# A change to a kernel

A Trainium2 kernel in raw Bass. Each change is traced through the code before it is run; then its result is given, and at the end why.

## The inputs

From the reference program:

~~~python
kernel_name = 'mk_cond_resid_d4_seqx_r8_2f5918'
~~~

The reference program's inputs, by name, type and shape:

~~~text
x: float32 [32, 32, 256]
itok_Bx257_0_4111: int32 [32, 257]
itok_B_37_3939: int32 [32]
itok_B_1_198: int32 [32]
itok_B_0_7: int32 [32]
fside_8xS_0: float32 [8, 32]
L0_cond_Wq: float32 [256, 256]
L0_cond_Wk: float32 [128, 256]
L0_cond_Wv: float32 [128, 256]
L0_cond_Wo: float32 [256, 256]
L0_cond_q_norm_scale: float32 [32]
L0_cond_k_norm_scale: float32 [32]
L0_cond_k_blocks: float32 [4112, 4, 16, 32]
L0_cond_v_blocks: float32 [4112, 4, 16, 32]
L1_cond_weights: float32 [200, 32, 32]
L2_cond_weights: float32 [8, 32, 32]
L3_cond_Wg: float32 [256, 1024]
L3_cond_Wu: float32 [256, 1024]
L3_cond_Wd: float32 [1024, 256]
L3_cond_Ag: float32 [8, 256, 16]
L3_cond_Bg: float32 [8, 16, 1024]
L3_cond_Au: float32 [8, 256, 16]
L3_cond_Bu: float32 [8, 16, 1024]
L3_cond_Ad: float32 [8, 1024, 16]
L3_cond_Bd: float32 [8, 16, 256]
~~~

## The kernel

This version passes the check below. Parts that the changes do not touch are left out, as marked.

~~~python
from contextlib import ExitStack
import concourse.bass as bass
import numpy as np
from concourse import mybir
F32 = mybir.dt.float32
F16 = mybir.dt.float16
F32R = mybir.dt.float32r
I32 = mybir.dt.int32
ALU = mybir.AluOpType
ACT = mybir.ActivationFunctionType
AX = mybir.AxisListType
P = 128
B, T, D = 32, 32, 256
H, G, HD = 8, 4, 32
GS = H // G
HALF = HD // 2
BLOCK, WINDOW = 16, 128
# ... lines 18 to 20 left out
NG = B // GB
NPAIR = NG // 2
KD = D // P
SPAN = WINDOW + T
OLD = 9
SLOTS = 11
WIDTH = SLOTS * BLOCK
BT = 8
NT = B // BT
BK = BT * OLD
BP = BT * SLOTS
BACK = WINDOW // BLOCK
WS = 3
NW = B * WS
# ... lines 35 to 47 left out
BIG = 2.0 ** 100
TWO_PI = 2.0 * np.pi
PI_PARTS = (6.28125, 0.0019350051879882812, 3.019915981956753e-07)
MAGIC = 1.5 * 2.0 ** 23
# ... lines 52 to 58 left out
C128, C128_N = layout([("ident", P), ("pair", 2), ("sample", GB), ("eye", T), ("tok", 1), ("adapter", 1),
                       ("freq", HALF), ("hide", SPAN), ("posbig", SPAN)])
C96, C96_N = layout([("off", BLOCK), ("wslot", 1), ("wrow", 1),
                     ("later", NW)])
C32, C32_N = layout([("tile", NT), ("eighth", BT), ("spread_writer", NW), ("four", NG), ("eye32", B),
                     ("spread_four", P), ("group", GB * NG), ("own", WIDTH)])
def tables():
# ... lines 66 to 72 left out
    put(a, C128, "ident", np.eye(P))
    put(a, C128, "hide", np.where((i > t) & (i <= WINDOW + t), 0.0, -BIG))
    put(a, C128, "posbig", i * BIG)
# ... lines 76 to 78 left out
    put(a, C128, "tok", t)
    put(a, C128, "adapter", p[:, None] // RANK)
    half = np.arange(HALF, dtype=np.float32) / np.float32(HALF)
    put(a, C128, "freq", (np.float32(1.0) / np.power(np.float32(THETA), half))[None, :])
    w = np.arange(NW)
    b = np.zeros((NW, C96_N), np.float32)
# ... lines 85 to 89 left out
    put(b, C96, "later", w[:, None] > w[None, :])
    put(c, C32, "eighth", s % BT == np.arange(BT)[None, :])
    put(c, C32, "tile", s // BT == np.arange(NT)[None, :])
    put(c, C32, "spread_writer", s == (w // WS)[None, :])
    put(c, C32, "four", s // GB == np.arange(NG)[None, :])
    put(c, C32, "eye32", np.eye(B))
# ... lines 96 to 98 left out
    j, o = np.arange(WIDTH)[None, :] // BLOCK, np.arange(WIDTH)[None, :] % BLOCK
# ... lines 100 to 121 left out
     "up2", ("pt0", 0), ("pt1", 0), ("split", "g1"), "gate3", ("pv", 0), ("split", "u1"), "up3", ("wo", 0), ("use", "g1"), "gate4", ("mix", 0),
     ("gather", 0), ("load", 3), ("use", "u1"), "up4", ("split", "d0"), "gate5", "up5", ("kt", 1), ("split", "d1"),
     "gate6", "up6", ("scores", 1), ("mask", 2), "gate7", ("den", 1), ("split", "ad"), "up7", ("xt", 0), ("xf", 0),
     ("use", "d0"), ("use", "d1"), "down00", "down01", ("split", "bd"), ("pt0", 1), "down10", ("pt1", 1), "down11",
     ("use", "ad"), "down_lora0", ("pv", 1), ("gather", 1), "down_lora1", ("wo", 1), "tail0", ("mix", 1), "tail1",
     ("xt", 1), ("use", "bd"), "tail2", ("xf", 1)])
SPLITS = ("a", "g0", "b0", "u0", "b1", "g1", "u1", "d0", "d1", "ad", "bd")
SUMS = 6
KHALF = NG // 2
VK_BANKS = (1, 2, 3, 4)
Q_BANKS = (5, 6, 1, 2)
QT_BANKS = (3, 4, 5, 6)
MIX_BANKS = ((1, 1), (0, 2))
SMALL = {"slots": (0, 0, NT), "writer": (0, 4, 8), "later": (0, 8, 24), "pos": (7, 0, NG), "lens": (7, 32, 64), "subj": (0, 64, 96),
         "scale": (0, 96, 224), "rows": (0, 224, 224 + WIDTH), "place": (0, 400, 400 + B + NG), "bias": (0, 440, 448),
         "qscale": (0, 448, 512)}
def build(nc, x, table, lens, cond, subj, side, Wq, Wk, Wv, Wo, qs, ks, kb, vb, w1, w2,
          Wg, Wu, Wd, Ag, Bg, Au, Bu, Ad, Bd, c128, c96, c32, out):
    ctx = ExitStack()
    with ctx:
        def sb(name, shape, dt=F32):
            return ctx.enter_context(nc.sbuf_tensor(name, shape, dt))
        def share(*layers):
            sizes, made = [], []
            for layer in layers:
                with ExitStack() as inner:
                    made.append([inner.enter_context(nc.sbuf_tensor(name, shape, dt)) for name, shape, dt in layer])
                sizes.append(sum(-(-int(np.prod(shape[1:])) * (2 if dt == F16 else 4) // 32) * 8
                                 for _, shape, dt in layer))
            sb(f"place_of_{layers[0][0][0]}", [P, max(sizes)])
            return made
        def sem(name):
            return ctx.enter_context(nc.semaphore(name))
        table_rows = nc.dram_tensor("table_rows", (2 * TILE_ROWS + NEW_ROWS, KV), F32, kind="Internal").ap()
        mix_rows = nc.dram_tensor("mix_rows", (2, B, T * T), F32, kind="Internal").ap()
        k128 = sb("k128", [P, C128_N])
        k96 = sb("k96", [NW, C96_N])
        k32 = sb("k32", [B, C32_N])
        ones = sb("ones", [P, P])
        primer = sb("primer", [P, 1])
        def c1(name):
            return k128[:, C128[name][0]:C128[name][1]]
        def c9(name):
            return k96[:, C96[name][0]:C96[name][1]]
        def c3(name):
            return k32[:, C32[name][0]:C32[name][1]]
        ident = c1("ident")
        (gu_raw,), (gu_low,) = share([("gu_raw", [P, 2 * KD, FF], F32)], [("gu_low", [P, 2 * KD, FF], F32R)])
        (b_raw,), (b_low,) = share([("b_raw", [NR, 2 * FF], F32)], [("b_low", [NR, 2 * FF], F32R)])
        (sq0, sq1), (ad_raw,), (ad_low,) = share(
            [("sq0", [P, KHALF * KH], F32), ("sq1", [P, KHALF * KH], F32)],
            [("ad_raw", [P, NF * NR], F32)], [("ad_low", [P, NF * NR], F32R)])
        (a_raw,), (a_low,) = share([("a_raw", [P, 2 * KD * NR], F32)], [("a_low", [P, 2 * KD * NR], F32R)])
        (first_bd, second_bd), (d_raw,), (d_low,) = share(
            [("first_bd", [P, NG, P], F32), ("second_bd", [P, NG, P], F32)],
            [("d_raw", [P, NF * D], F32)], [("d_low", [P, NF * D], F32R)])
        (bd_raw,), (bd_low,) = share([("bd_raw", [NR, D], F32)], [("bd_low", [NR, D], F32R)])
        gu_high = sb("gu_high", [P, 2 * KD, FF], F32R)
        (mix_raw,), (first_t,), (d_high,) = share(
            [("mix_raw", [B, 2, T * T], F32)], [("first_t", [P, NG, P], F32)], [("d_high", [P, NF * D], F32R)])
        (wq_raw, wk_raw, wv_raw, w_vkq), (b_high,) = share(
            [("wq_raw", [P, 2, D], F32), ("wk_raw", [P, D], F32), ("wv_raw", [P, D], F32),
             ("w_vkq", [P, KD, 512], F32)],
            [("b_high", [NR, 2 * FF], F32R)])
        (wo_raw,), (ad_high,) = share([("wo_raw", [P, 2, GS, G * HD], F32)], [("ad_high", [P, NF * NR], F32R)])
        a_high = sb("a_high", [P, 2 * KD * NR], F32R)
        bd_high = sb("bd_high", [NR, D], F32R)
        w_o = sb("w_o", [P, GS, D])
# ... lines 190 to 194 left out
        gate_k, up_k, half_d = slice(0, KD), slice(KD, 2 * KD), NF * D // 2
        WEIGHTS = {"a": thirds((a_raw, a_high, a_low), slice(0, 2 * KD * NR)),
# ... lines 197 to 201 left out
                   "bd": thirds((bd_raw, bd_high, bd_low), slice(0, D))}
# ... lines 203 to 214 left out
        blk = sb("blk", [B, SLOTS])
        own_blk = sb("own_blk", [B, SLOTS, BT])
        wblk = sb("wblk", [B, B, WS])
        four_len = sb("four_len", [B, NG])
        diag_len = sb("diag_len", [B, B])
# ... lines 220 to 223 left out
        thresh = sb("thresh", [P, B])
        xs = sb("xs", [P, NG, D])
# ... lines 226 to 229 left out
        (q_cos,), (mask1, p_near1, prob_near1, o_t1), (h_low,) = share(
            [("q_cos", [P, NG, H * HD], F32)],
            [("mask1", [P, GB, SPAN], F32), ("p_near1", [P, 2 * P], F32), ("prob_near1", [P, 2, GB, T], F32),
             ("o_t1", [P, GS, GB, T], F32)],
# ... lines 234 to 241 left out
        q_bd = sb("q_bd", [P, NG, GB, 2, GS, T])
        blk_i = sb("blk_i", [BP, NT], I32)
        wblk_f = sb("wblk_f", [NW, 1])
        k_raw = early[:, 0:BELEMS]
        v_raw = early[:, BELEMS:2 * BELEMS]
        wr_off = sb("wr_off", [NW, 1])
        wr_d = sb("wr_d", [NW, BLOCK])
        wr_e = sb("wr_e", [NW, BLOCK])
        wr_f = sb("wr_f", [NW, BLOCK])
        written = sb("written", [NW, BLOCK])
        writes = sb("writes", [NW, BLOCK], F16)
        alive = sb("alive", [NW, BLOCK], F16)
        blk_diag = sb("blk_diag", [B, SLOTS, B])
        later_same = sb("later_same", [NW, NW], F16)
        same = sb("same", [NW, SLOTS, NT, BT], F16)
        moved_by = sb("moved_by", [B, WIDTH])
        rows = sb("rows", [B, WIDTH])
# ... lines 259 to 263 left out
        bias = sb("bias", [P, NG])
# ... lines 265 to 274 left out
        o_t = (sb("o_t0", [P, GS, GB, T]), o_t1)
# ... lines 276 to 285 left out
        ((angle, turn, rest, trig, rope_c, rope_s, k_sin0, k_sin1, q_spread),
         (low_raw, low_high, lowd_raw, lowd_high, th0, th1, th2, gs0, gs1),
         (low_low, _, lowd_low)) = share(
            [("angle", [P, NG, HALF], F32), ("turn", [P, NG, HALF], F32), ("rest", [P, 2, NG, HALF], F32),
             ("trig", [P, 2, NG, HALF], F32), ("rope_c", [P, 2, NG, HD], F32), ("rope_s", [P, 2, NG, HD], F32),
             ("k_sin0", [P, KHALF, KH], F32), ("k_sin1", [P, KHALF, KH], F32),
             ("q_spread", [P, GS, 2, NG, GB, 2], F32)],
# ... lines 293 to 304 left out
        psum = ctx.enter_context(nc.psum_tensor("bank", [P, 8, 512], F32))
        bank = [psum[:, n, :] for n in range(8)]
# ... lines 307 to 309 left out
        k128_in = sem("k128_in")
# ... lines 311 to 314 left out
        x_in = [sem(f"x_in{half}") for half in range(2)]
        wvk_in = sem("wvk_in")
        wq_in = sem("wq_in")
        wo_in = sem("wo_in")
        w_in = {name: sem(f"w_in_{name}") for name in SPLITS}
        high_ready = sem("high_ready")
        split_ready = sem("split_ready")
        ones_set = sem("ones_set")
        zero_set = sem("zero_set")
# ... lines 324 to 329 stand in the diff
        v_in = sem("v_in")
        k_out = [sem(f"k_out{t}") for t in range(NT)]
        v_out = [sem(f"v_out{t}") for t in range(NT)]
        new_out = sem("new_out")
        xt_psum = sem("xt_psum")
        xt_ready = sem("xt_ready")
        w_psum = sem("w_psum")
        w_ready = sem("w_ready")
        arg_ready = sem("arg_ready")
# ... lines 339 to 356 left out
        later_ready = sem("later_ready")
        later_psum = sem("later_psum")
        alive_ready = sem("alive_ready")
        bdiag_ready = sem("bdiag_ready")
        brow_psum = sem("brow_psum")
        same_ready = sem("same_ready")
# ... lines 363 to 365 left out
        place_ready = sem("place_ready")
# ... lines 367 to 371 left out
        vector_order = sem("vector_order")
# ... lines 373 to 422 left out
        def over(ap, axis, n):
            ap = ap.unsqueeze(axis)
            shape = list(ap.shape)
            shape[axis] = n
            return ap.broadcast_to(shape)
        LOW_BANKS, HIGH_BANKS = bank[0:4], bank[4:8]
        def turned(r, b):
            return b[1 + 2 * r][:, 0:2 * P]
        def heads(b):
            lo = 0 if b is LOW_BANKS else 4
            return psum[:, lo:lo + 4, 0:2 * T].rearrange("p s (h t) -> p s h t", h=GS)
        def small(name, rows=P):
            at = SMALL[name]
            return psum[0:rows, at[0], at[1]:at[2]]
        blk_rows = psum[0:NW, 7, 0:NT * BP]
        wblk_rows = psum[0:NW, 7, NT * BP:NT * BP + NW]
        later_writes = small("later", NW)
        FFN_BANKS = bank[4:8]
# ... lines 441 to 443 left out
        def _(sp):
            sp.dma_start(len_i[:, 0:1], lens.rearrange("(b o) -> b o", o=1)).then_inc(lens_in, 16)
            sp.dma_start(k96[:, :], c96).then_inc(k96_in, 16)
            sp.dma_start(k128[:, 0:C128["hide"][0]], c128[:, 0:C128["hide"][0]]).then_inc(k128_in, 16)
# ... lines 448 to 452 left out
            for a in range(2):
                for h in range(GS):
                    sp.dma_start(wo_raw[:, a, h, :].rearrange("p (g d) -> p g d", g=G),
                                 Wo[a * P:(a + 1) * P, :].rearrange("p (g h d) -> p g h d", g=G, h=GS)[:, :, h, :]
                                 ).then_inc(wo_in, 16)
# ... lines 458 to 513 left out
            for t in range(2, NT):
# ... lines 515 to 528 left out
        def _(pool):
            pool.memset(ones[:, :], 1.0).then_inc(ones_set, 1)
# ... lines 531 to 547 left out
            def prepare(n, r):
                t = n // 2
                pool.wait_ge(place_ready, 1)
# ... lines 551 to 563 left out
            def normalise(n, r):
                for half in range(2):
# ... lines 566 to 568 left out
                    scale = rden[r][:, 4 * half:4 * half + 4]
                    pool.tensor_tensor(v, v, over(scale, 2, P), ALU.mult).then_inc(prob_ready, 1)
                    pool.tensor_tensor(prob_near[twin(n)][:, :, s, :].rearrange("p c s i -> p s c i"),
                                       prob[twin(n)][:, s, :, P:SPAN],
                                       over(scale.rearrange("p (s c) -> p s c", c=2), 3, T),
                                       ALU.mult).then_inc(prob_ready, 1)
# ... lines 575 to 591 left out
        def _(act):
            act.dma_start(tab_i[:, :], table).then_inc(tab_in, 16)
            act.dma_start(k32[:, :], c32).then_inc(k32_in, 16)
            act.dma_start(xs[:, 0:4, :], x[0:16, :, :].rearrange("(g s) t d -> (s t) g d", s=GB)).then_inc(x_in[0], 16)
            for n, s in enumerate((ks, qs)):
                act.dma_start(scale_in_row[:, n, :], s.rearrange("(o d) -> o d", o=1)).then_inc(scale_in, 16)
            act.dma_start(subj_i[:, :], subj.rearrange("(b o) -> b o", o=1)).then_inc(subj_in, 16)
            act.dma_start(cond_i[:, :], cond.rearrange("(b o) -> b o", o=1)).then_inc(cond_in, 16)
            def take_xt(half, k):
                act.wait_ge(xt_psum, 2 * half + k + 1)
                act.copy(x_t[:, k, 4 * half:4 * half + 4, :].rearrange("p g t -> p (g t)"),
                         bank[1 + 2 * half + k][:, :]).then_inc(xt_ready, 1)
            act.wait_ge(ones_set, 1)
            act.activation(primer[:, :], ones[:, 0:1], ACT.Sin)
            act.wait_ge(w_psum, 1)
            act.copy(w_vkq[:, :, 0:KV], bank[5][:, :].rearrange("p (k c) -> p k c", k=KD)).then_inc(w_ready, 1)
            for half in range(2):
                for k in range(KD):
                    take_xt(half, k)
# ... lines 611 to 616 stand in the diff
                n = 2 * i % KHALF
                act.activation(sq[i // 2][:, n * KH:(n + 2) * KH].rearrange("p (t c) -> p t c", c=KH), src[:, :, KH:KV],
                               ACT.Square).then_inc(sq_ready, 1)
                act.copy(new_kv[:, 2 * i:2 * i + 2, KH:KV], src[:, :, 0:KH]).then_inc(v_ready, 1)
            def square_q(i):
                act.wait_ge(q_psum, i + 1)
                act.wait_ge(ssum_ready, i + 1)
                act.activation(sq[i % 2][:, :], bank[Q_BANKS[i]][:, :], ACT.Square).then_inc(sq_ready, 1)
            def root(at, lo, hi):
                act.wait_ge(meansq_ready, at)
                act.activation(rms[:, lo:hi], meansq[:, lo:hi], ACT.Sqrt).then_inc(rms_ready, 1)
            def take_qt(i):
                act.wait_ge(qt_psum, i + 1)
                src = bank[QT_BANKS[i]][:, :].rearrange("p (n s c) -> p (n s) c", n=2, s=GB)
                for c in range(2):
                    last = act.mul(q_bd[:, 2 * i:2 * i + 2, :, c, :, :].rearrange("p n s h t -> p (n s) (h t)"), src,
                                   c1("pair")[:, c:c + 1])
                last.then_inc(qt_ready, 1)
            for i in range(4):
                take_vk(i)
            root(1, 0, KHALF * G)
            act.wait_ge(w_psum, 2)
            for h in range(GS):
# ... lines 640 to 647 stand in the diff
            act.wait_ge(bias_psum, 1)
            act.copy(bias[:, :], small("bias")).then_inc(bias_ready, 1)
            take_qt(0)
            root(3, NG * G, NG * (G + H))
            act.activation(primer[:, :], ones[:, 0:1], ACT.Exp)
            for i in range(1, NPAIR):
                take_qt(i)
            def attention(stage, n, r, b, pair):
                first = isinstance(pair, int) and pair == 0
                if stage == "kt":
                    if n == 1:
                        return
                    act.wait_ge(kt_psum, n + 1)
                    act.copy(k_t[twin(n)][:, :, 0:P], b[0][:, :].rearrange("p (s i) -> p s i", s=GB)).then_inc(far_kt_ready, 1)
                elif stage == "scores":
                    for half in range(2):
                        act.wait_ge(ntop_ready, 2 * n + half + 1)
                        for j in range(4 * half, 4 * half + 4):
                            v = prob[twin(n)][:, j // 2, j % 2, :]
                            last = act.activation(v, v, ACT.Exp, bias=ntop[r][:, j:j + 1], scale=qscale[:, n, j:j + 1],
# ... lines 668 to 675 left out
                elif stage == "mix":
                    act.wait_ge(mix_psum, n + 1)
                    act.wait_ge(bias_ready, 1)
                    act.activation(xs[:, n, :], b[2][:, 0:D], ACT.Identity, bias=bias[:, n:n + 1]).then_inc(x3_ready, 1)
# ... lines 680 to 689 left out
            def ffn(piece, m):
# ... lines 691 to 693 left out
                if piece.startswith("up"):
                    f = int(piece[2:])
                    act.wait_ge(gu_psum, NF * m + f + 1)
                    act.activation(th[f % 3][:, :], FFN_BANKS[f % 3][:, 0:PAIR_TOK], ACT.Tanh,
                                   scale=0.5).then_inc(tanh_ready, 1)
# ... lines 699 to 705 left out
            def steps(order, m, pair):
                first_pair = order is START_ORDER
                for step in order:
# ... lines 709 to 712 left out
                    elif step[0] == "prod":
                        act.wait_ge(mixer_psum, step[1] + 1)
                        act.copy(mixer[:, 4 * step[1]:4 * step[1] + 4, :].rearrange("p g c -> p (g c)"),
                                 bank[MIX_BANKS[step[1]][1]][:, :]).then_inc(mixer_ready, 1)
# ... lines 717 to 726 left out
        def _(dve):
            count = [0]
            def then(ins):
                count[0] += 1
                ins.then_inc(vector_order, 1)
                dve.wait_ge(vector_order, count[0])
# ... lines 733 to 737 left out
            then(dve.tensor_scalar(len_i[:, 1:2], len_i[:, 0:1], BLOCK - 1, None, ALU.bitwise_and))
            then(dve.tensor_copy(len_f[:, 0:2], len_i[:, 0:2]))
            dve.wait_ge(k32_in, 16)
            dve.tensor_scalar(four_len[:, :], c3("four"), len_f[:, 0:1], None, ALU.mult)
            dve.tensor_scalar(diag_len[:, :], c3("eye32"), len_f[:, 0:1], None, ALU.mult).then_inc(pos_ready, 1)
            dve.wait_ge(tab_in, 16)
            then(dve.tensor_copy(tab_f[:, BACK:BACK + NBLK], tab_i[:, :]))
            width = SLOTS + 255
            for k in range(7, -1, -1):
                width -= 1 << k
                then(dve.copy_predicated(tab_f[:, 0:width], over(bits[:, 4 + k], 1, width),
                                         tab_f[:, 1 << k:width + (1 << k)]))
            then(dve.tensor_copy(blk[:, :], tab_f[:, 0:SLOTS]))
# ... lines 751 to 756 stand in the diff
            dve.wait_ge(k96_in, 16)
            then(dve.tensor_tensor(wr_off[:, :], c9("wslot"), small("writer", NW)[:, 3:4], ALU.subtract))
            then(dve.tensor_scalar(wr_d[:, :], c9("off"), wr_off[:, 0:1], None, ALU.add))
            then(dve.tensor_scalar(wr_e[:, :], wr_d[:, :], c9("wrow"), None, ALU.add))
            then(dve.scalar_tensor_tensor(wr_f[:, :], wr_d[:, :], 0.0, wr_e[:, :], ALU.is_ge, ALU.mult))
            then(dve.scalar_tensor_tensor(written[:, :], wr_d[:, :], float(T - 1), wr_f[:, :], ALU.is_le, ALU.mult))
# ... lines 763 to 788 stand in the diff
            dve.tensor_scalar(scale_row[:, 1, :, HALF:HD], scale_row[:, 0, :, 0:HALF], -1.0, None, ALU.mult)
# ... lines 790 to 798 stand in the diff
                    last = dve.tensor_tensor(dst[:, n, :, :].rearrange("p g (a f) -> p g a f", a=2),
                                             over(trig[:, t, :, :], 2, 2),
                                             over(scale.rearrange("p (a f) -> p a f", a=2), 1, NG), ALU.mult)
                then(last)
            dve.wait_ge(scale_psum, 1)
            dve.wait_ge(sin_ready, 1)
            dve.tensor_scalar(adapt[:, :], small("subj"), c1("adapter"), None, ALU.is_equal)
            rope_table(0)
            def products(dst_s, dst_c, src, n, groups, nh):
                for a in range(2):
                    mine, other = slice(a * HALF, (a + 1) * HALF), slice((1 - a) * HALF, (2 - a) * HALF)
                    dve.tensor_tensor(dst_s[:, :, :, mine], src[:, :, :, other], over(rope_s[:, n, groups, mine], 2, nh),
                                      ALU.mult)
                return dve.tensor_tensor(dst_c, src, over(rope_c[:, n, groups, :], 2, nh), ALU.mult)
            def by_head(ap, nh):
                return ap.rearrange("p t (h d) -> p t h d", h=nh)
            def k_products(i):
                dve.wait_ge(v_ready, i + 1)
                n = slice(2 * i % KHALF, 2 * i % KHALF + 2)
                products(by_head(k_sin[i // 2][:, n, :], G), by_head(k_cos[i // 2][:, n, :], G),
                         by_head(bank[VK_BANKS[i]][:, :].rearrange("p (t c) -> p t c", t=2)[:, :, KH:KV], G), 0,
                         slice(2 * i, 2 * i + 2), G).then_inc(k_used, 1)
            def sum_squares(j, upto, lo):
                dve.wait_ge(sq_ready, upto)
                dve.tensor_reduce(ssum[:, lo:lo + 16], sq[j % 2][:, :].rearrange("p (a d) -> p a d", d=HD), AX.X, ALU.add
                                  ).then_inc(ssum_ready, 1)
            def mean_squares(upto, lo, hi):
                dve.wait_ge(ssum_ready, upto)
                dve.tensor_scalar(meansq[:, lo:hi], ssum[:, lo:hi], 1.0 / HD, EPS, ALU.mult, ALU.add
                                  ).then_inc(meansq_ready, 1)
            def k_finish(j):
                lo, hi = 16 * j, 16 * (j + 1)
                sum_squares(j, 2 * j + 2, lo)
                mean_squares(j + 1, lo, hi)
                dve.wait_ge(k_used, 2 * j + 2)
                k3 = k_sin[j][:, :, :].rearrange("p t c -> p (t c)")
                then(dve.tensor_tensor(k3, k3, k_cos[j][:, :, :].rearrange("p t c -> p (t c)"), ALU.add))
                dve.wait_ge(rms_ready, j + 1)
                then(dve.reciprocal(rstd[:, lo:hi], rms[:, lo:hi]))
                dve.tensor_tensor(by_head(new_kv[:, 4 * j:4 * j + 4, 0:KH], G), by_head(k_sin[j][:, :, :], G),
# ... lines 839 to 847 stand in the diff
            dve.wait_ge(mix_in, 32)
            dve.tensor_scalar(mix_raw[:, :, ::T + 1], mix_raw[:, :, ::T + 1], 1.0, None, ALU.add).then_inc(mix_eye, 1)
            dve.wait_ge(rows_psum, 1)
            won, own = small("rows", B), c3("own")
            then(dve.scalar_tensor_tensor(moved_by[:, :], won, float(TILE_ROWS - 1), own, ALU.add, ALU.subtract))
            then(dve.scalar_tensor_tensor(moved_by[:, :], won, 0.0, moved_by[:, :], ALU.is_gt, ALU.mult))
            then(dve.tensor_tensor(rows[:, :], moved_by[:, :], own, ALU.add))
            width = WIDTH
            for k in (3, 2, 1, 0):
                width -= 1 << k
                last = dve.copy_predicated(rows[:, 0:width], over(bits[:, k], 1, width), rows[:, 1 << k:width + (1 << k)])
# ... lines 859 to 864 stand in the diff
                sum_squares(i, 4 + i + 1, NG * G + 16 * i)
            def q_rotate(i):
                dve.wait_ge(q_psum, NPAIR)
                groups = slice(2 * i, 2 * i + 2)
                products(by_head(q_sin[:, groups, :], H), by_head(q_cos[:, groups, :], H),
                         by_head(bank[Q_BANKS[i]][:, :].rearrange("p (t c) -> p t c", t=2), H), 1, groups, H
                         ).then_inc(q_used, 1)
            def q_products(i):
                q_sums(i)
# ... lines 874 to 881 left out
            then(dve.reciprocal(rstd[:, q_at], rms[:, q_at]))
            q_rstd = rstd[:, q_at].rearrange("p (n h c e) -> p n h c e", h=GS, c=2, e=2)
            for c in range(2):
                for h in range(GS):
                    last = dve.tensor_tensor(q_spread[:, h, :, :, :, c].rearrange("p e n s -> p n s e"),
                                             over(q_rstd[:, :, h, c, :], 2, GB),
                                             over(over(c1("sample"), 1, NG), 3, 2), ALU.mult)
            last.then_inc(spread_ready, 1)
            dve.wait_ge(qscale_psum, 1)
            dve.tensor_scalar(qscale[:, :, :].rearrange("p n j -> p (n j)"), small("qscale"), SCALE, None, ALU.mult
# ... lines 892 to 895 left out
            def make_mask(n):
                if n == 1:
                    dve.wait_ge(qt_psum, NPAIR)
                for s in range(GB):
                    last = dve.scalar_tensor_tensor(mask[twin(n)][:, s, :], c1("posbig"), thresh[:, GB * n + s:GB * n + s + 1],
                                                    c1("hide"), ALU.subtract, ALU.min)
                last.then_inc(mask_ready, 1)
            def attention(stage, n, r, b, pair):
# ... lines 904 to 911 left out
                elif stage == "scores":
                    dve.wait_ge(mask_ready, n + 1)
                    for half in range(2):
                        dve.wait_ge(scores_psum, 2 * n + half + 1)
                        dve.nop(nofuse=True)
                        for j in range(4 * half, 4 * half + 4):
                            s = (j // 2) % 2
                            last = dve.tensor_tensor_reduce(
                                prob[twin(n)][:, j // 2, j % 2, :], b[(2, 0)[half] + j % 2][:, s * SPAN:(s + 1) * SPAN],
                                mask[twin(n)][:, j // 2, :], 1.0, -3.0e38, ALU.add, ALU.max, top[r][:, j:j + 1])
# ... lines 922 to 924 left out
                        dve.scalar_tensor_tensor(ntop[r][:, q], top[r][:, q], -1.0, qscale[:, n, q], ALU.mult, ALU.mult
# ... lines 926 to 937 left out
                elif stage == "wo":
                    dve.wait_ge(wo_psum, n + 1)
                    dve.tensor_tensor(xs[:, n, :], b[0][:, 0:D], xs[:, n, :], ALU.add).then_inc(x1_ready, 1)
# ... lines 941 to 948 left out
            def h_whole(m, f):
# ... lines 950 to 952 left out
                dve.scalar_tensor_tensor(gs[f % 2][:, :], th[f % 3][:, :], 1.0, b[:, 0:PAIR_TOK], ALU.add,
                                         ALU.mult).then_inc(gs_ready, 1)
                dve.wait_ge(gs_ready, at)
                dve.scalar_tensor_tensor(hf[f % 2][:, :], b[:, PAIR_TOK:], 0.5, gs[f % 2][:, :], ALU.mult,
                                         ALU.mult).then_inc(hf_ready, 1)
            def ffn(piece, m):
                if piece == "adapt":
                    dve.wait_ge(low_psum, m + 1)
                    for a in range(2):
                        last = dve.tensor_tensor(
                            low_raw[:, a * PAIR_TOK:(a + 1) * PAIR_TOK].rearrange("p (s t) -> p s t", t=T),
                            FFN_BANKS[3][:, a * PAIR_TOK:(a + 1) * PAIR_TOK].rearrange("p (s t) -> p s t", t=T),
                            over(adapt[:, 2 * GB * m:2 * GB * m + 2 * GB], 2, T), ALU.mult)
# ... lines 966 to 976 left out
                elif piece == "down_lora1":
                    dve.wait_ge(lowd_psum, m + 1)
                    dve.tensor_tensor(lowd_raw[:, :].rearrange("p (s t) -> p s t", t=T),
                                      FFN_BANKS[0][:, 0:PAIR_TOK].rearrange("p (s t) -> p s t", t=T),
                                      over(adapt[:, 2 * GB * m:2 * GB * m + 2 * GB], 2, T), ALU.mult
# ... lines 982 to 985 left out
                elif piece == "tail2":
                    for r in R:
                        dve.wait_ge(down_psum, 2 * m + r + 1)
                        dve.wait_ge(x3_ready, 2 * m + r + 1)
                        dve.tensor_tensor(row(xs, 2 * m + r), FFN_BANKS[3 - r][:, 0:D], row(xs, 2 * m + r), ALU.add
                                          ).then_inc(y_ready, 1)
            def steps(order, m, pair):
                first_pair = order is START_ORDER
                for step in order:
# ... lines 995 to 999 left out
                    elif step[0] == "first":
                        dve.wait_ge(firstt_psum, step[1] + 1)
                        dve.tensor_copy(first_t[:, 4 * step[1]:4 * step[1] + 4, :].rearrange("p g c -> p (g c)"),
                                        bank[MIX_BANKS[step[1]][0]][:, :]).then_inc(firstt_ready, 1)
# ... lines 1004 to 1008 left out
            def take_low(name):
                dve.wait_ge(high_ready, SPLITS.index(name) + 1)
                raw, high, low = WEIGHTS[name]
                dve.tensor_tensor(low, raw, high.bitcast(F32), ALU.subtract).then_inc(split_ready, 1)
            steps(START_ORDER, -1, 0)
            steps(FIRST_ORDER, 0, 1)
            for m in range(1, NPAIR - 1):
                steps(LOOP_ORDER, m, m + 1)
            for piece in FFN_PIECES:
# ... lines 1018 to 1037 stand in the diff
                for j, w in enumerate((wv_raw, wk_raw)):
                    last = pe.transpose(bank[5][:, (2 * k + j) * P:(2 * k + j + 1) * P], w[:, k * P:(k + 1) * P], ident)
            last.then_inc(w_psum, 1)
            for half in range(2):
                pe.wait_ge(x_in[half], 16)
                for k in range(KD):
                    for g in range(4):
# ... lines 1045 to 1053 stand in the diff
                        last = pe.matmul(bank[dst][:, t * D:(t + 1) * D], x_t[:, k, 2 * i + t, :], w_vkq[:, k, cols],
                                         start=(k == 0), stop=(k == KD - 1))
                last.then_inc(done, 1)
            def project_vk(i):
                pe.wait_ge(xt_ready, 2 + 2 * (i // 2))
                project(i, VK_BANKS[i], slice(0, KV), vk_psum)
            def project_q(i):
                if i >= 2:
                    pe.wait_ge(k_used, i - 1)
                project(i, Q_BANKS[i], slice(KV, 512), q_psum)
            def turn_q(i):
                if i == 0:
                    pe.wait_ge(k_used, 4)
                pe.wait_ge(q_used, i + 1)
                for n in range(2):
                    for h in range(GS):
                        dst = bank[QT_BANKS[i]][:, n * GS * P:(n + 1) * GS * P].rearrange(
                            "p (s h t) -> p h s t", s=GB, h=GS)[:, h, :, :]
                        for k, part in enumerate((q_cos, q_sin)):
                            last = pe.matmul(dst, part[:, 2 * i + n, h * KH:(h + 1) * KH], ident, start=(k == 0),
                                             stop=(k == 1))
# ... lines 1075 to 1085 stand in the diff
            for k in range(KD):
                for j in range(2):
                    last = pe.transpose(bank[6][:, (2 * k + j) * P:(2 * k + j + 1) * P],
# ... lines 1089 to 1094 stand in the diff
                at = SMALL["rows"][1] + j * BLOCK
# ... lines 1096 to 1102 stand in the diff
            pe.wait_ge(wo_in, 64)
            for h in range(GS):
                for a in range(2):
                    last = pe.transpose(bank[7][:, h * D + a * P:h * D + (a + 1) * P], wo_raw[:, a, h, :], ident)
            last.then_inc(w_psum, 1)
            pe.wait_ge(shift_ready, 1)
            at = SMALL["place"][1]
            pe.transpose(bank[0][:, at:at + B], rows[:, 0:P], ident[0:B, 0:B])
            for s in range(GB):
                last = pe.matmul(bank[0][s * T:(s + 1) * T, at + B:at + B + NG], rows[:, P:SPAN],
                                 c3("group")[:, s * NG:(s + 1) * NG], start=True, stop=True, tile_position=(0, s * T))
            last.then_inc(place_psum, 1)
            turn_q(0)
            pe.wait_ge(side_in, 16)
            at = SMALL["bias"][1]
            for s in range(GB):
                last = pe.matmul(bank[0][s * T:(s + 1) * T, at:at + NG], side_b[:, :], c3("group")[:, s * NG:(s + 1) * NG],
                                 start=True, stop=True, tile_position=(0, s * T))
            last.then_inc(bias_psum, 1)
            turn_q(1)
            turn_q(2)
            pe.wait_ge(spread_ready, 1)
            pe.wait_ge(bias_ready, 1)
            at = SMALL["qscale"][1:]
            for q in range(2 * GS):
                e, h = q // GS, q % GS
                last = pe.matmul(bank[0][q * T:(q + 1) * T, at[0]:at[1]], c1("eye"),
# ... lines 1130 to 1133 left out
            def turn_first(half):
# ... lines 1135 to 1139 left out
                for g in range(4):
                    last = pe.transpose(bank[MIX_BANKS[half][0]][:, g * P:(g + 1) * P], first_bd[:, 4 * half + g, :], ident)
                last.then_inc(firstt_psum, 1)
            def compose(half):
# ... lines 1144 to 1146 left out
                for g in range(4):
                    last = pe.matmul(bank[MIX_BANKS[half][1]][:, g * P:(g + 1) * P], first_t[:, 4 * half + g, :],
                                     second_bd[:, 4 * half + g, :], start=True, stop=True)
                last.then_inc(mixer_psum, 1)
            def attention(stage, n, r, b, pair):
                first = isinstance(pair, int) and pair == 0
                if stage == "kt":
                    pe.wait_ge(kv_in[r], (pair + 1) * (GB + 1) * 16)
                    if first and r == 0:
                        pe.wait_ge(place_ready, 1)
# ... lines 1157 to 1169 left out
                    for s in range(GB):
                        pe.transpose(b[0][:, s * P:(s + 1) * P], far[r][:, s, 0:G * HD], ident)
                    pe.transpose(b[1][:, 0:P], near[r][:, 0:G * HD], ident).then_inc(kt_psum, 1)
# ... lines 1173 to 1194 left out
                elif stage in ("pt0", "pt1"):
                    half = int(stage[2])
                    pe.wait_ge(prob_ready, 4 * n + 2 * half + 1)
                    for j in range(4):
                        last = pe.transpose(b[2 + half][:, j * P:(j + 1) * P],
                                            prob[twin(n)][:, 2 * half + j // 2, j % 2, 0:P], ident)
                    last.then_inc(pfar_psum, 1)
                    if half:
                        pe.wait_ge(prob_ready, 4 * n + 4)
                        for c in range(2):
                            last = pe.transpose(b[0][:, c * P:(c + 1) * P],
                                                prob_near[twin(n)][:, c, :, :].rearrange("p s i -> p (s i)"), ident)
# ... lines 1207 to 1228 left out
                elif stage == "wo":
                    pe.wait_ge(o_ready, n + 1)
                    for h in range(GS):
                        last = pe.matmul(b[0][:, 0:D], o_t[twin(n)][:, h, :, :].rearrange("p s t -> p (s t)"), w_o[:, h, :],
                                         start=(h == 0), stop=(h == GS - 1))
                    last.then_inc(wo_psum, 1)
                elif stage == "mix":
                    pe.wait_ge(x1_ready, n + 1)
                    pe.wait_ge(mixer_ready, n // 4 + 1)
                    pe.matmul(b[2][:, 0:D], mixer[:, n, :], xs[:, n, :],
                              start=True, stop=True).then_inc(mix_psum, 1)
                elif stage == "xt":
# ... lines 1241 to 1243 left out
                    for k in range(KD):
                        last = pe.transpose(turned(r, b)[:, k * P:(k + 1) * P], xs[:, n, k * P:(k + 1) * P], ident)
# ... lines 1246 to 1254 left out
            def ffn(piece, m):
# ... lines 1256 to 1297 left out
                elif piece == "tail2":
                    pe.wait_ge(lowd_ready, m + 1)
                    for r in R:
                        product(FFN_BANKS[3 - r][:, 0:D], [x[:, r * P:(r + 1) * P] for x in m_lowd],
# ... lines 1302 to 1308 left out
            def down(r, k):
                product(FFN_BANKS[3 - r][:, 0:D], [x[:, k, r * P:(r + 1) * P] for x in m_h],
# ... lines 1311 to 1331 left out
NAMES = [("x", "x"), ("itok_Bx257_0_4111", "table"), ("itok_B_37_3939", "lens"), ("itok_B_1_198", "cond"),
         ("itok_B_0_7", "subj"), ("fside_8xS_0", "side"), ("L0_cond_Wq", "Wq"), ("L0_cond_Wk", "Wk"),
# ... lines 1334 to 1337 left out
def kernel(**inputs):
# ... lines 1339 to 1350 left out
    args["out"] = nc.dram_tensor("out", (B, T, D), F32, kind="ExternalOutput").ap()
# ... lines 1352 to 1354 left out
~~~

## The check

Each version is built for the chip and then run in the instruction-level simulator with its race detector on. The run must end, and the outputs must be finite and agree with the reference within bounds. A version can fail by a data race, a semaphore race, a deadlock, NaN or inf, wrong values, a read of memory that it has not written, or a refusal by the build. The simulator fills memory that was never written with NaN and refuses most reads of bytes that still belong to an earlier tile.

## Change 1, to the kernel above

~~~diff
--- before.py
+++ after.py
@@ -324,6 +324,7 @@
         slot_ready = sem("slot_ready")
         slot_psum = sem("slot_psum")
         pos_ready = sem("pos_ready")
+        pos_psum = sem("pos_psum")
         tab_in = sem("tab_in")
         blk_ready = sem("blk_ready")
         k_in = sem("k_in")
@@ -611,6 +612,7 @@
             act.wait_ge(arg_ready, 1)
             act.activation(trig[:, :, :, :].rearrange("p a g f -> p (a g f)"),
                            rest[:, :, :, :].rearrange("p a g f -> p (a g f)"), ACT.Sin).then_inc(sin_ready, 1)
+            act.activation(primer[:, :], ones[:, 0:1], ACT.Sqrt)
             def take_vk(i):
                 act.wait_ge(vk_psum, i + 1)
                 src = bank[VK_BANKS[i]][:, :].rearrange("p (t c) -> p t c", t=2)
@@ -640,8 +642,9 @@
                 last = act.copy(w_vkq[:, :, KV + h * KH:KV + (h + 1) * KH].rearrange("p k (g d) -> p k g d", g=G),
                                 bank[6][:, :].rearrange("p (k g h d) -> p k g h d", k=KD, g=G, h=GS)[:, :, :, h, :])
             last.then_inc(w_ready, 1)
+            square_q(0)
             root(2, KHALF * G, NG * G)
-            for i in range(4):
+            for i in range(1, 4):
                 square_q(i)
             act.wait_ge(w_psum, 3)
             act.copy(w_o[:, :, :].rearrange("p h d -> p (h d)"), bank[7][:, :]).then_inc(w_ready, 1)
@@ -751,6 +754,16 @@
             dve.tensor_tensor(own_blk[:, :, :], over(blk[:, :], 2, BT), over(c3("eighth"), 1, SLOTS), ALU.mult)
             dve.tensor_tensor(wblk[:, :, :], over(blk[:, BACK:SLOTS], 1, B), over(c3("eye32"), 2, WS), ALU.mult
                               ).then_inc(slot_ready, 1)
+            dve.wait_ge(k128_in, 16)
+            dve.wait_ge(pos_psum, 1)
+            dve.tensor_scalar(thresh[:, :], small("lens"), -BIG, BIG * WINDOW, ALU.mult, ALU.add)
+            then(dve.scalar_tensor_tensor(angle[:, :, :], over(small("pos"), 2, HALF), c1("tok"),
+                                          over(c1("freq"), 1, NG), ALU.add, ALU.mult))
+            flat = angle[:, :, :].rearrange("p g f -> p (g f)")
+            t1 = turn[:, :, :].rearrange("p g f -> p (g f)")
+            r2 = rest[:, :, :, :].rearrange("p a g f -> p a (g f)")
+            then(dve.tensor_scalar(t1, flat, 1.0 / TWO_PI, MAGIC, ALU.mult, ALU.add))
+            then(dve.tensor_scalar(t1, t1, -MAGIC, None, ALU.add))
             dve.wait_ge(slot_psum, 1)
             dve.tensor_copy(blk_i[:, :], small("slots", BP)).then_inc(blk_ready, 1)
             then(dve.tensor_copy(wblk_f[:, :], small("writer", NW)[:, 0:1]))
@@ -763,26 +776,12 @@
             dve.tensor_scalar(writes[:, :], written[:, :], 0.0, None, ALU.is_gt)
             dve.scalar_tensor_tensor(later_same[:, :], wblk_rows, wblk_f[:, 0:1], c9("later"), ALU.is_equal, ALU.mult
                                      ).then_inc(later_ready, 1)
-            dve.wait_ge(k128_in, 16)
-            dve.tensor_scalar(thresh[:, :], small("lens"), -BIG, BIG * WINDOW, ALU.mult, ALU.add)
-            then(dve.scalar_tensor_tensor(angle[:, :, :], over(small("pos"), 2, HALF), c1("tok"),
-                                          over(c1("freq"), 1, NG), ALU.add, ALU.mult))
-            flat = angle[:, :, :].rearrange("p g f -> p (g f)")
-            t1 = turn[:, :, :].rearrange("p g f -> p (g f)")
-            r2 = rest[:, :, :, :].rearrange("p a g f -> p a (g f)")
-            then(dve.tensor_scalar(t1, flat, 1.0 / TWO_PI, MAGIC, ALU.mult, ALU.add))
-            then(dve.tensor_scalar(t1, t1, -MAGIC, None, ALU.add))
             then(dve.scalar_tensor_tensor(r2[:, 0, :], t1, -PI_PARTS[0], flat, ALU.mult, ALU.add))
             then(dve.scalar_tensor_tensor(r2[:, 0, :], t1, -PI_PARTS[1], r2[:, 0, :], ALU.mult, ALU.add))
             then(dve.scalar_tensor_tensor(r2[:, 0, :], t1, -PI_PARTS[2], r2[:, 0, :], ALU.mult, ALU.add))
             then(dve.tensor_scalar(r2[:, 0, :], r2[:, 0, :], 3.1415925, -3.1415925, ALU.min, ALU.max))
             then(dve.scalar_tensor_tensor(r2[:, 1, :], r2[:, 0, :], -1.0, r2[:, 0, :], ALU.mult, ALU.max))
             dve.tensor_scalar(r2[:, 1, :], r2[:, 1, :], -float(np.pi / 2), None, ALU.add).then_inc(arg_ready, 1)
-            dve.tensor_tensor(blk_diag[:, :, :], over(blk[:, :], 2, B), over(c3("eye32"), 1, SLOTS), ALU.mult
-                              ).then_inc(bdiag_ready, 1)
-            dve.wait_ge(later_psum, 1)
-            dve.scalar_tensor_tensor(alive[:, :], later_writes, 0.0, written[:, :], ALU.is_equal, ALU.mult
-                                     ).then_inc(alive_ready, 1)
             dve.wait_ge(scale_in, 32)
             then(dve.tensor_scalar(scale_row[:, 0, :, :], scale_in_row[:, :, :], -1.0, -1.0, ALU.mult, ALU.add))
             dve.tensor_copy(scale_row[:, 1, :, 0:HALF], scale_row[:, 0, :, HALF:HD])
@@ -790,9 +789,11 @@
             dve.wait_ge(subj_in, 16)
             then(dve.tensor_copy(subj_f[:, :], subj_i[:, :]))
             dve.tensor_scalar(diag_subj[:, :], c3("eye32"), subj_f[:, 0:1], None, ALU.mult).then_inc(scale_ready, 1)
-            dve.wait_ge(brow_psum, 1)
-            dve.tensor_scalar(same[:, :, :, :].rearrange("w j t b -> w (j t b)"), blk_rows, wblk_f[:, 0:1], None,
-                              ALU.is_equal).then_inc(same_ready, 1)
+            dve.tensor_tensor(blk_diag[:, :, :], over(blk[:, :], 2, B), over(c3("eye32"), 1, SLOTS), ALU.mult
+                              ).then_inc(bdiag_ready, 1)
+            dve.wait_ge(later_psum, 1)
+            dve.scalar_tensor_tensor(alive[:, :], later_writes, 0.0, written[:, :], ALU.is_equal, ALU.mult
+                                     ).then_inc(alive_ready, 1)
             def rope_table(n):
                 for a, (dst, t) in enumerate(((rope_c, 1), (rope_s, 0))):
                     scale = small("scale")[:, a * 2 * HD:(a + 1) * 2 * HD].rearrange("p (n d) -> p n d", n=2)[:, n, :]
@@ -839,9 +840,11 @@
                                   over(rstd[:, lo:hi].rearrange("p (t h) -> p t h", h=G), 3, HD), ALU.mult
                                   ).then_inc(k_ready, 1)
             k_products(0)
-            rope_table(1)
             k_products(1)
             k_finish(0)
+            dve.wait_ge(brow_psum, 1)
+            dve.tensor_scalar(same[:, :, :, :].rearrange("w j t b -> w (j t b)"), blk_rows, wblk_f[:, 0:1], None,
+                              ALU.is_equal).then_inc(same_ready, 1)
             k_products(2)
             k_products(3)
             k_finish(1)
@@ -859,6 +862,7 @@
                 if k:
                     then(last)
             last.then_inc(shift_ready, 1)
+            rope_table(1)
             dve.wait_ge(place_psum, 1)
             dve.tensor_copy(place_i[:, :], small("place")).then_inc(place_ready, 1)
             def q_sums(i):
@@ -1018,20 +1022,23 @@
                 ffn(piece, NPAIR - 1)
         @block.tensor
         def _(pe):
+            def keep_busy(times):
+                for _ in range(times):
+                    pe.matmul(bank[6][:, 0:P], ones[:, :], ones[:, :], start=True, stop=True)
+            pe.wait_ge(ones_set, 1)
+            keep_busy(6)
             pe.wait_ge(k32_in, 16)
-            pe.wait_ge(ones_set, 1)
             pe.wait_ge(pos_ready, 1)
             pe.matmul(small("writer", NW)[:, 2:4], c3("spread_writer"), len_f[:, 0:2], start=True, stop=True)
             pe.matmul(small("pos"), c3("spread_four"), four_len[:, :], start=True, stop=True)
-            pe.matmul(small("lens"), ones[0:B, :], diag_len[:, :], start=True, stop=True)
+            pe.matmul(small("lens"), ones[0:B, :], diag_len[:, :], start=True, stop=True).then_inc(pos_psum, 1)
+            keep_busy(5)
             pe.wait_ge(slot_ready, 1)
             pe.matmul(small("slots", BP), own_blk[:, :, :].rearrange("s j b -> s (j b)"), c3("tile"), start=True, stop=True)
             pe.matmul(small("writer", NW)[:, 0:2], wblk[:, :, :].rearrange("s w n -> s (w n)"), ones[0:B, 0:2],
                       start=True, stop=True)
             pe.matmul(wblk_rows, ones[0:B, 0:NW], wblk[:, :, :].rearrange("s w n -> s (w n)"), start=True, stop=True
                       ).then_inc(slot_psum, 1)
-            pe.wait_ge(later_ready, 1)
-            pe.matmul(later_writes, later_same[:, :], writes[:, :], start=True, stop=True).then_inc(later_psum, 1)
             pe.wait_ge(k128_in, 16)
             pe.wait_ge(wvk_in, 32)
             for k in range(KD):
@@ -1045,9 +1052,8 @@
                         last = pe.transpose(bank[1 + 2 * half + k][:, g * P:(g + 1) * P],
                                             xs[:, 4 * half + g, k * P:(k + 1) * P], ident)
                     last.then_inc(xt_psum, 1)
-            pe.wait_ge(bdiag_ready, 1)
-            pe.matmul(blk_rows, ones[0:B, 0:NW], blk_diag[:, :, :].rearrange("s j m -> s (j m)"), start=True, stop=True
-                      ).then_inc(brow_psum, 1)
+            pe.wait_ge(later_ready, 1)
+            pe.matmul(later_writes, later_same[:, :], writes[:, :], start=True, stop=True).then_inc(later_psum, 1)
             def project(i, dst, cols, done):
                 for t in range(2):
                     for k in range(KD):
@@ -1075,11 +1081,14 @@
                 last.then_inc(qt_psum, 1)
             pe.wait_ge(w_ready, 1)
             project_vk(0)
+            project_vk(1)
             pe.wait_ge(scale_ready, 1)
             pe.matmul(small("scale"), ones[0:1, :], scale_row[:, :, :, :].rearrange("p a n d -> p (a n d)"),
                       start=True, stop=True)
             pe.matmul(small("subj"), ones[0:B, :], diag_subj[:, :], start=True, stop=True).then_inc(scale_psum, 1)
-            project_vk(1)
+            pe.wait_ge(bdiag_ready, 1)
+            pe.matmul(blk_rows, ones[0:B, 0:NW], blk_diag[:, :, :].rearrange("s j m -> s (j m)"), start=True, stop=True
+                      ).then_inc(brow_psum, 1)
             project_vk(2)
             project_vk(3)
             pe.wait_ge(wq_in, 16)
@@ -1089,6 +1098,7 @@
                                         wq_raw[:, j, k * P:(k + 1) * P], ident)
             last.then_inc(w_psum, 1)
             pe.wait_ge(w_ready, 2)
+            project_q(0)
             pe.wait_ge(alive_ready, 1)
             pe.wait_ge(same_ready, 1)
             for j in range(SLOTS):
@@ -1096,7 +1106,6 @@
                 last = pe.matmul(bank[0][0:B, at:at + BLOCK], same[:, j, :, :].rearrange("w t b -> w (t b)"), alive[:, :],
                                  start=True, stop=True)
             last.then_inc(rows_psum, 1)
-            project_q(0)
             project_q(1)
             project_q(2)
             project_q(3)
~~~

### Trace

1. The hunks in order.
   - New semaphore `pos_psum`.
   - ACT: an added `Sqrt` into `primer` after the `Sin`.
   - ACT: `square_q(0)` moves ahead of `root(2, ...)`.
   - DVE: the thresh/angle/turn block (bank 7 `lens` and `pos`) moves from after `later_ready` to before `wait_ge(slot_psum, 1)`, under `pos_psum`.
   - DVE: `blk_diag` and `alive` move behind `scale_ready`; `same` moves behind `k_finish(0)`; `rope_table(1)` moves behind `shift_ready`.
   - PE: `keep_busy` matmuls into bank 6; `pos_psum` on the lens matmul; the `later_writes` matmul goes behind the x transposes; scale/subj and `blk_rows` go behind `project_vk(1)`; `project_q(0)` goes ahead of the rows matmuls.

2. `keep_busy`: `pe.matmul(bank[6][:, 0:P], ones[:, :], ones[:, :], start=True, stop=True)`. `ones` is written by Pool, and `pe.wait_ge(ones_set, 1)` now stands before the first call. Output is 128 fp32 columns, 512 bytes of one bank. The next printed users of bank 6 are the wq transposes, on the same PE queue; the Trainium skill's PSUM page says PSUM writes land in issue order. ACT reads bank 6 only after `w_psum` 2. This is clean.

3. The moved DVE reads. Who writes `small("pos")` (bank 7, columns 0 to 8) and `small("lens")` (bank 7, 32 to 64)? The two PE matmuls before `pos_psum`; the lens one is the last and carries the increment, and matmuls complete in order. So the data is there when `dve.wait_ge(pos_psum, 1)` passes. `tok` and `freq` come in with `k128_in`, awaited just above. Values are right.

4. Does anything else touch bank 7 while DVE reads it? On PE, after `keep_busy(5)`: `pe.wait_ge(slot_ready, 1)`, then slots (bank 0), writer 0:2 (bank 0), then `pe.matmul(wblk_rows, ...)`. `wblk_rows = psum[0:NW, 7, NT * BP:NT * BP + NW]`: NT = 32/8 = 4, BP = 8*11 = 88, NW = 96, so bank 7, columns 352 to 448, partitions 0 to 95. The bytes are disjoint from 0 to 64, but bank and quadrants 0 to 2 are the same.

5. Is that write ordered against the DVE reads? DVE order is now: `slot_ready` increment, `wait_ge(k128_in, 16)`, `wait_ge(pos_psum, 1)`, thresh read, angle read, three more ops, then `wait_ge(slot_psum, 1)`. PE needs only `slot_ready` = 1, which DVE posts before both reads. DVE needs only `pos_psum` = 1, posted before the `wblk_rows` matmul. No semaphore runs from the angle read to that matmul, nor from that matmul to the thresh read. Before the change, `wait_ge(slot_psum, 1)` stood ahead of both reads and ordered them.

6. Could timing keep them apart? `slot_ready` = 1 releases PE and DVE together: PE has two tiny matmuls and then `wblk_rows`; DVE has thresh of 32 columns and angle over NG by 16. If `k128_in` is late the reads move later, beside or past the PE write. In every case no edge exists. The Trainium skill's PSUM page states that a TensorE write and a VectorE read on one bank and quadrant raise `PSUM_COLLISION` even at disjoint columns, and that nothing arbitrates. This is an unordered PSUM bank conflict.

7. Is bank-level order something this kernel otherwise keeps? `pe.wait_ge(bias_ready, 1)` precedes the qscale matmuls, at columns 448 to 512 of bank 0, beside bias at 440 to 448 that ACT reads; the columns do not overlap, so that wait orders the bank alone.

8. Second place: `alive` reads `later_writes` (bank 0, 8 to 24). DVE now does it after the `scale_ready` increment. PE, after `project_vk(1)`, waits `scale_ready` and writes `small("scale")` (bank 0, 96 to 224) and subj (64 to 96). `alive_ready` is awaited by PE only before the rows matmuls. So the alive read and the scale write are unordered on bank 0; formerly alive preceded `scale_ready`. Same kind of fault.

9. Third place: `rope_table(1)` reads `small("scale")` in bank 0 after `last.then_inc(shift_ready, 1)`. PE, on `shift_ready`, does `pe.transpose(bank[0][:, at:at + B], rows[:, 0:P], ...)` at columns 400 on. Again no edge between them; the order used to come through `k_finish(0)`, `meansq_ready`, `root(1)` and `w_ready` 2.

10. `blk_rows` (bank 7, 0 to 352) overlaps the pos and lens bytes. PE waits `bdiag_ready`, posted by DVE after the `angle` read, each read closed by `then`; thresh precedes it in DVE order. `later_same` reads `wblk_rows` before `bdiag_ready` too. That overlap is ordered.

11. Deadlock question around `square_q(0)`. It needs `q_psum` 1 and `ssum_ready` 1. `project_q(0)` needs `w_ready` 2, which ACT posts just before `square_q(0)`; `ssum_ready` 1 comes from `k_finish(0)`. `root(2)` then needs `meansq_ready` 2 from `k_finish(1)`, whose sum needs `sq_ready` 4, from the four `take_vk`. `k_finish(1)` waits `rms_ready` 2, posted by `root(2)`. `same` waits `brow_psum`, which needs `bdiag_ready`, posted before any k work. `later_psum` needs `later_ready` and `x_in`, both free of `alive`. No cycle. `sq_ready` 5 stays with `square_q(0)`, so counts hold.

12. `square_q(0)` overwrites `sq[0]` only after `ssum_ready` 1, the reduce of `sq0` by `k_finish(0)`. `rope_table(1)` still ends in `then(last)` and precedes the q products, so the second table is written before use. The added `Sqrt` writes `primer`, which no printed line reads.

13. Weighing: values, counts and waits for progress hold. Three bank conflicts are unordered, the earliest being the `wblk_rows` matmul on bank 7 against the thresh and angle reads. The missing order holds on every schedule, and the two sides are released by the same increment. The forecast is a data race on a PSUM bank, met first there. The remaining doubt is that all three pairs have disjoint columns.

Verdict before the run: it fails with a data race (chance of passing: 10 in 100).

### Result

The version failed with a data race.

~~~text
PsumBankConflict: PSUM bank conflict (core 0): PE WRITE(bank) and the earlier DVE READ(bank) both use PSUM bank 7, partitions 0-31, and nothing orders them: the earlier instruction is DVE instruction #32 and engine PE is only synchronized with DVE instructions through #30.
Prior Instruction I-880 : DVE TensorScalarPtr out=[dt.float32@angle_set:[[128, 128], [1, 128]]] in=[dt.float32@bank_set+3584:[[4096, 128], [1, 8], [0, 16]], dt.float32@k128_set+166:[[504, 128], [1, 1]], dt.float32@k128_set+168:[[504, 128], [0, 8], [1, 16]]] op0=AluOpType.add reverse0=False op1=AluOpType.mult reverse1=False apply_transpose=False is_tensor_scalar_addr=False is_scalar_tensor_tensor=True is_tensor_tensor_scan=False negate_second_output=False  update:S[vector_order]++1
Current Instruction I-1611 :  PE Matmult out=[dt.float32@bank_set+3936:[[4096, 96], [1, 96]]] in=[dt.float32@wblk_set:[[96, 32], [1, 96]], dt.float32@ones_set:[[128, 32], [1, 96]]] start_tensor_calc=True stop_tensor_calc=True tile_size=(32, 128) tile_position=(0, 0)  update:S[slot_psum]++1
~~~

## Trying a fix

Step 5 found this: the message's DVE read of `bank_set+3584` into `angle` and its PE write at `+3936` are the bank 7 pair, PE knowing DVE only through #30. PE must await both reads. Steps 8 and 9 name the bank 0 slips, mended too.

~~~diff
--- before.py
+++ after.py
@@ -757,7 +757,7 @@
             dve.wait_ge(k128_in, 16)
             dve.wait_ge(pos_psum, 1)
-            dve.tensor_scalar(thresh[:, :], small("lens"), -BIG, BIG * WINDOW, ALU.mult, ALU.add)
             then(dve.scalar_tensor_tensor(angle[:, :, :], over(small("pos"), 2, HALF), c1("tok"),
                                           over(c1("freq"), 1, NG), ALU.add, ALU.mult))
+            dve.tensor_scalar(thresh[:, :], small("lens"), -BIG, BIG * WINDOW, ALU.mult, ALU.add).then_inc(pos_ready, 1)
             flat = angle[:, :, :].rearrange("p g f -> p (g f)")
             t1 = turn[:, :, :].rearrange("p g f -> p (g f)")
@@ -856,4 +856,5 @@
             then(dve.scalar_tensor_tensor(moved_by[:, :], won, 0.0, moved_by[:, :], ALU.is_gt, ALU.mult))
             then(dve.tensor_tensor(rows[:, :], moved_by[:, :], own, ALU.add))
+            rope_table(1)
             width = WIDTH
             for k in (3, 2, 1, 0):
@@ -863,5 +864,4 @@
                     then(last)
             last.then_inc(shift_ready, 1)
-            rope_table(1)
             dve.wait_ge(place_psum, 1)
             dve.tensor_copy(place_i[:, :], small("place")).then_inc(place_ready, 1)
@@ -1038,4 +1038,5 @@
             pe.matmul(small("writer", NW)[:, 0:2], wblk[:, :, :].rearrange("s w n -> s (w n)"), ones[0:B, 0:2],
                       start=True, stop=True)
+            pe.wait_ge(pos_ready, 2)
             pe.matmul(wblk_rows, ones[0:B, 0:NW], wblk[:, :, :].rearrange("s w n -> s (w n)"), start=True, stop=True
                       ).then_inc(slot_psum, 1)
@@ -1084,4 +1085,5 @@
             project_vk(1)
             pe.wait_ge(scale_ready, 1)
+            pe.wait_ge(alive_ready, 1)
             pe.matmul(small("scale"), ones[0:1, :], scale_row[:, :, :, :].rearrange("p a n d -> p (a n d)"),
                       start=True, stop=True)
~~~

The second `pos_ready` follows both bank 7 reads, `alive_ready` precedes the scale write, and `rope_table(1)` sits between `rows_psum` and the shifts that release the place transposes. DVE reaches each increment without the PE work it releases, so no cycle appears. The second `pos_ready` increment is ordered after the first wait through `pos_psum`. The risk left is a left-out user of `pos_ready` or of a moved step; passing is likely. Chance of passing: 86 in 100.

The patched version failed with a data race.

~~~text
RaceCondition: Single-core race (core 0)
WRITE(primer) without proper synchronization with prior op WRITE(primer) which is Activation instruction #8, but this WRITE is only synchronized with Activation instructions through #0.
Prior Instruction I-430 : ACT Activation wait:S[ones_set]>=1 out=[dt.float32@primer_set:[[1, 128], [1, 1]]] in=[dt.float32@ones_set:[[128, 128], [1, 1]], 0, 1, 0] func=ActivationFunctionType.Sin 
Current Instruction I-443 : ACT Activation out=[dt.float32@primer_set:[[1, 128], [1, 1]]] in=[dt.float32@ones_set:[[128, 128], [1, 1]], 0, 1, 0] func=ActivationFunctionType.Sqrt 
~~~

### A second try, on top of the first

The bank 7 fault is gone; another that it hid now shows. Prior I-430 is the `Sin` into `primer`, ACT instruction #8; current I-443 is the added `Sqrt` into `primer`, with ACT known to itself only through #0. The waits between are on `w_psum`, `xt_psum` and `arg_ready`, raised by PE and DVE, and none of those engines waited for an ACT instruction at or after #8. Program order alone does not count as completion. The added `Sqrt` line set it off. A repair can let ACT see its own completion past #8. The copy that posts `w_ready` 1 comes after the `Sin`, so waiting for it suffices. It is chosen over `sin_ready` because it completes earlier. The later `Exp` into `primer` already follows `square_q`, whose `ssum_ready` comes from DVE after `sq_ready`, past the `Sqrt`.

~~~diff
--- before.py
+++ after.py
@@ -613,4 +613,5 @@
             act.activation(trig[:, :, :, :].rearrange("p a g f -> p (a g f)"),
                            rest[:, :, :, :].rearrange("p a g f -> p (a g f)"), ACT.Sin).then_inc(sin_ready, 1)
+            act.wait_ge(w_ready, 1)
             act.activation(primer[:, :], ones[:, 0:1], ACT.Sqrt)
             def take_vk(i):
~~~

`w_ready` 1 is posted by an ACT copy issued after the first `primer` write, so its wait orders that write before the `Sqrt`. The later increments of `w_ready` come from ACT behind this wait and cannot race with it. The copy is already issued, so no deadlock arises. What remains is a further fault hidden so far, in the moved bank 0 steps or `square_q(0)`; each appears ordered by its semaphores. Chance of passing: 86 in 100.

The patched version passed the check.

The run bears out the order on `primer`, and no bank conflict remains; the patched version was not run on a chip. The first try's wait on `pos_ready` cures the bank 7 conflict, and the second try's wait orders the two `primer` writes. No printed line reads `primer`, so on the printed lines this second wait changes no value that is used and serves to satisfy the check. The hunks on bank 0 were never tested alone, so neither is proven. Given up: `wblk_rows` now waits for both bank 7 reads and so for `k128_in`, scale waits for `alive_ready`, and `rope_table(1)` no longer overlaps the place transposes.

## Why change 1 failed

Two engines that touch one PSUM bank and quadrant need an order even where their columns are disjoint. Before the change `dve.wait_ge(slot_psum, 1)`, released by the `wblk_rows` matmul, stood ahead of the reads. A chip can meet this fault: the Trainium skill's PSUM page says such a write and read collide when they fall at the same time.

Second rule, as this check reports it: two ACT writes to the same bytes need a wait that covers the first, directly or through another engine, or an explicit drain between them. Before the change no `Sqrt` wrote `primer` there.

The trace in hindsight. The forecast was right. Steps 4 and 5 decided it.

Step 5 is wrong in "three more ops": two DVE ops, both on `t1`, stand between the angle read and the `slot_psum` wait. Step 6 is wrong in "releases PE and DVE together", echoed in step 13: DVE posts `slot_ready`, and its reads wait on `k128_in` and `pos_psum`. Step 10 is wrong in "each read closed by `then`": only the angle read is; the thresh `tensor_scalar` has no `then` and is covered by its earlier place in DVE order. The step's conclusion stands.

Step 12 asked only who reads `primer`. It missed that the added `Sqrt` overwrites what the `Sin` wrote with no wait between that covers the `Sin`, the race that the second run reported.

The further conflicts of steps 8 and 9 were not reported. The patched version orders both: PE awaits `alive_ready` before the scale matmul, and `rope_table(1)` precedes `shift_ready`.

To carry over. When PSUM reads are moved ahead of a semaphore wait, list the other engines' reads and writes of the same bank and quadrant that the wait used to order, disjoint columns included. For an added write to a scratch tile, look for the earlier write as well as for readers.
